# A change to a kernel

A Trainium2 kernel in raw Bass. Each change is traced through the code before it is run; then its result is given, and at the end why.

## The inputs

The reference program's inputs, by name, type and shape:

~~~text
L0_attn_x: float32 [8, 512, 128]
L0_attn_wq: float32 [128, 128]
L0_attn_bq: float32 [128]
L0_attn_wk: float32 [128, 128]
L0_attn_bk: float32 [128]
L0_attn_wv: float32 [128, 128]
L0_attn_bv: float32 [128]
L0_attn_wp: float32 [128, 128]
L0_attn_bp: float32 [128]
L0_ffn_weight: float32 [128, 128]
L0_ffn_bias: float32 [128]
~~~

## The kernel

This version passes the check below. Parts that the changes do not touch are left out, as marked.

~~~python
from contextlib import ExitStack
import numpy as np
import concourse.bass as bass
from concourse import mybir
F32 = mybir.dt.float32
F32R = mybir.dt.float32r
BF16 = mybir.dt.bfloat16
U32 = mybir.dt.uint32
ALU = mybir.AluOpType
ACT = mybir.ActivationFunctionType
X = mybir.AxisListType.X
P = 128
# ... lines 13 to 15 left out
LN_EPS = 1e-5
N_HEAD = 16
MAGIC = 1.5 * 2.0 ** 20
# ... lines 19 to 25 stand in the diff
    NP = H // 2
    NG = H // 4
    SLOTS = 10
    NB = C // BLOCK
    VW = 32
# ... lines 31 to 33 left out
    with ExitStack() as ctx:
        def sb(name, shape, dt=F32):
            return ctx.enter_context(nc.sbuf_tensor(name, shape, dt))
        def ps(name, shape):
            return ctx.enter_context(nc.psum_tensor(name, shape, F32))
        def sem(name):
            return ctx.enter_context(nc.semaphore(name))
        tab = sb("tab", [P, 2 * T + 2 * P])
        cos, sin = tab[:, 0:T], tab[:, T:2 * T]
        ident = tab[:, 2 * T:2 * T + P]
# ... lines 44 to 51 stand in the diff
        half4 = sb("half4", [P, NT])
# ... lines 53 to 60 stand in the diff
        qs = [sb(f"qs{i}", [P, NP, T], F32R) for i in range(2)]
        ks = [sb(f"ks{i}", [P, NP, 2, T], F32R) for i in range(2)]
        val = [sb(f"val{i}", [P, NT, H, VW]) for i in range(2)]
        negmax = sb("negmax", [P, 2, 2, 2, NT])
        maxrow = sb("maxrow", [16, 2, P], F32R)
        prob = [sb(f"prob{i}", [P, SLOTS, T]) for i in range(2)]
# ... lines 67 to 85 left out
        x2 = sb("x2", [P, NT, P])
        max_ps = [ps(f"max_ps{i}", [P, T]) for i in range(3)]
        exp_ps = [ps(f"exp_ps{i}", [P, T]) for i in range(2)]
        val_ps = ps("val_ps", [P, T])
# ... lines 90 to 96 stand in the diff
        parts_out = [sem("q_parts_out"), sem("k_parts_out")]
        q_stacked = sem("q_stacked")
        k_stacked = sem("k_stacked")
        maxrow_in = sem("maxrow_in")
        stored = sem("stored")
        cleared_stacks = sem("cleared_stacks")
        ones_set = sem("ones_set")
        constants_set = sem("constants_set")
        masks_cast = sem("masks_cast")
# ... lines 106 to 111 stand in the diff
        max_full = sem("max_full")
        max_done = sem("max_done")
        exp_full = sem("exp_full")
# ... lines 115 to 142 left out
        nmr2_done = sem("nmr2_done")
        x2_done = sem("x2_done")
        block = ctx.enter_context(nc.Block())
        x_tiles = x.rearrange("b (i p) c -> b p i c", p=P)
        out_tiles = out.rearrange("b (i p) c -> b p i c", p=P)
        EXP_SCALE = float(np.float32(1.0 / np.sqrt(D)))
# ... lines 149 to 172 stand in the diff
            return not is_at(b, B - 2, B - 1)
        def misc_order(b):
            first, last = is_at(b, 0), is_at(b, B - 1)
            order = []
            for (g, k), what in MISC:
                if what in FRONT and not has_front(b) or last and (what == "v" or what == "max" and g == NG - 1):
                    continue
                if what == "linear" and is_at(b, 1):
                    continue
                if first and (what in BACK or what == "y" and g == 0):
                    if what == "y_back":
                        order.append(((g, k), "weights"))
                    continue
                order.append(((g, k), what))
            return order
# ... lines 188 to 196 stand in the diff
            def emptied(self, eng):
                eng.wait_ge(self.free, self.before + 1)
# ... lines 199 to 226 stand in the diff
                sp.dma_start(qs[par][64 * s + 32:64 * s + 33, 2 * g:2 * g + 2, :].bitcast(F32),
                             maxrow[8 * s:8 * s + 8, g % 2, :].bitcast(F32)).then_inc(maxrow_in, 16)
        def load_residual(sp, b):
            if not (is_at(b, 0)):
                sp.wait_ge(mv1_done, b)
# ... lines 232 to 243 stand in the diff
                if isinstance(f, int) and f < 2:
                    sp.wait_ge(cleared_stacks, 3 * (f + 1))
                else:
                    sp.wait_ge(exp_full, NG * SLOTS * (f - 1))
            sp.wait_ge(parts_out[which], PARTS_OUT[which] * (f + 1))
            for s in range(2):
                for r in range(2):
                    rows = slice(64 * s + 16 * r, 64 * s + 16 * r + 16)
                    part = r if which == 0 else 0
                    src = dram[part:part + 2, :, NP * s:NP * s + NP, :].rearrange("r d p t -> (r d) p t")
                    if which == 0:
                        sp.dma_start(qs[par][rows, :, :].bitcast(F32), src).then_inc(q_stacked, 16)
                    else:
                        sp.dma_start(ks[par][rows, :, s, :].bitcast(F32), src).then_inc(k_stacked, 16)
                if which == 0:
                    m = 64 * s + 32
                    sp.dma_start(qs[par][m:m + 1, :, :].bitcast(F32),
                                 ks[par][m + 8:m + 9, :, s, :].bitcast(F32)).then_inc(q_stacked, 16)
        def stack_ones(sp, par):
            sp.wait_ge(ones_set, 1)
# ... lines 264 to 306 stand in the diff
                body(i, 0)
                body(i + 1, 1)
            body(B - 2, 0)
            body(B - 1, 1)
# ... lines 311 to 317 stand in the diff
                use.take(pe)
# ... lines 319 to 331 stand in the diff
                    last = nc.tensor.matmul(use.ps[:, i * P:(i + 1) * P], source[:, i * P:(i + 1) * P],
                                            weights, start=True, stop=True)
                last.then_inc(use.full, 1)
# ... lines 335 to 340 stand in the diff
                if not (isinstance(n, int) and n < ago):
                    pe.wait_ge(max_done, n - ago + 1)
                if u < 4:
                    parts = [(u, 3, 0)]
                    diagonal, mask = bank[:, 3 * P:T], causal_bf[:, 0, :]
# ... lines 346 to 360 left out
            def softmax_bank(b, g, k, par):
                n = NG * SLOTS * b + SLOTS * g + k
                if k == 0:
                    pe.wait_ge(maxrow_in, 32 * (NG * b + g + 1))
# ... lines 365 to 372 left out
                for c, j, at in parts:
                    p, s = head(g, c)
                    last = nc.tensor.matmul(exp_ps[k % 2][:, at:at + T - j * P],
                                            ks[par][:, p, s, j * P:(j + 1) * P],
                                            qs[par][:, p, j * P:T], start=True, stop=True)
                last.then_inc(exp_full, 1)
            def value_part(b, g, j, par):
# ... lines 380 to 383 left out
                for c in range(4):
# ... lines 385 to 392 left out
                    last = nc.tensor.matmul(val_ps[32 * c:32 * c + VW, j * P:T],
                                            val[par][:, j, 4 * g + c, :], pr, start=j == 0, stop=j == 2,
                                            skip_group_check=True)
                if j == 2:
                    last.then_inc(val_full, 1)
            def turn_max(b, g, use):
                pe.wait_ge(max_done, SLOTS * (NG * b + g + 1))
                use.take(pe)
                nc.tensor.transpose(use.ps[0:16, 0:P], negmax[:, g % 2, :, :, :].rearrange("p s q i -> p (s q i)"),
                                    ident).then_inc(use.full, 1)
            def turn_y(b, g, use):
                pe.wait_ge(y_copied, NG * b + g + 1)
# ... lines 405 to 414 left out
            def linear(use, turned):
                turned.emptied(pe)
                token_rows(use, backT, fwT[:, :])
            def turn_weights(use):
                pe.wait_ge(fw_step, 12)
# ... lines 420 to 439 stand in the diff
                first = is_at(b, 0)
                order = dict(misc_order(b))
                for g in range(NG):
                    for k in range(SLOTS):
# ... lines 444 to 448 left out
                        if k in (0, 2, 4, 6) and not (first and g == 0):
# ... lines 450 to 452 left out
                            else:
                                value_part(b, g - 1, j, par)
                        what = order.get((g, k))
                        if what == "max":
                            turn_max(*((b, g + 1) if g < NG - 1 else (b + 1, 0)), misc_use(b, what, g))
# ... lines 458 to 469 stand in the diff
                            turn_y_back(misc_use(b, "y_back"), misc_use(b, "y", 0))
                        if what == "project":
                            project_out(misc_use(b, "project"), misc_use(b, "y_back"))
                        if what == "xd":
# ... lines 474 to 489 left out
            turn_xd(B - 1, TAIL["xd"])
            linear(TAIL["linear"], TAIL["xd"])
        @block.scalar
        def _(act):
# ... lines 494 to 503 stand in the diff
                use.filled(act)
                if not (is_at(b, 0) and g == 0):
                    act.wait_ge(maxrow_in, 32 * n)
                nc.scalar.activation(maxrow[:, g % 2, :], use.ps[0:16, 0:P], ACT.Copy).then_inc(use.free, 1)
            def exponentials(b, g, k):
                n = NG * SLOTS * b + SLOTS * g + k
                act.wait_ge(exp_full, n + 1)
                if k == 0 and not (is_at(b, 0) and g < 2):
                    act.wait_ge(val_full, NG * b + g - 1)
                nc.scalar.activation(prob[g % 2][:, k, :], exp_ps[k % 2][:, :], ACT.Exp,
                                     scale=EXP_SCALE).then_inc(exp_done, 1)
            def copy_y(b, g):
                n = NG * b + g
                act.wait_ge(val_full, n + 1)
                nc.scalar.activation(y_raw[:, g % 2, :], val_ps[:, :], ACT.Copy).then_inc(y_copied, 1)
            def norm(b, which, h, i, ready, done):
                if i == 0:
                    act.wait_ge(ready, b + 1)
                one = nc.scalar.activation(h[:, i, :], h[:, i, :], ACT.Identity,
                                           bias=nmr[:, which, i:i + 1], scale=rstd[:, which, i:i + 1])
                if i == NT - 1:
                    one.then_inc(done, 1)
            act.dma_start(tab[:, 2 * T:], tables[:, 2 * T:]).then_inc(first_in, 16)
# ... lines 527 to 541 stand in the diff
                    for k in range(SLOTS):
                        exponentials(b, g, k)
                        if order.get((g, k)) == "max":
                            if g < NG - 1:
                                max_rows(b, g + 1, misc_use(b, "max", g))
                            else:
                                max_rows(b + 1, 0, misc_use(b, "max", g))
# ... lines 549 to 556 stand in the diff
                                split_hi(b + 2, 1)
                        if is_at(b, 0):
                            if (g, k) == ACT_AT["y_back"]:
                                copy_misc(misc_use(b, "y_back"), fwT[:, :], P)
# ... lines 561 to 582 left out
            copy_misc(TAIL["xd"], backT[:, :])
            for i in range(NT):
                norm(B - 1, 1, x2, i, nmr2_done, x2_done)
        @block.vector
# ... lines 587 to 604 stand in the diff
                V.tensor_tensor(val[par][:, :, :, 0:D],
                                use.ps[:, :].rearrange("p (i h d) -> p i h d", i=NT, d=D), bias,
                                ALU.add).then_inc(use.free, 1)
            def row_maxima(b, g, u):
                dve.wait_ge(max_full, SLOTS * NG * b + SLOTS * g + u + 1)
                bank, _ = max_bank(g, u)
# ... lines 611 to 613 left out
                if u < 4:
                    p, h = u // 2, u % 2
                    reduce(nm[:, h, p, 3:4], bank[:, :]).then_inc(max_done, 1)
                elif u < 8:
                    p, h = (u - 4) // 2, u % 2
                    reduce(nm[:, h, p, 2:3], bank[:, 0:3 * P])
                    reduce(nm[:, h, p, 0:1], bank[:, 3 * P:T]).then_inc(max_done, 1)
# ... lines 621 to 623 left out
            def norm_y(b, g, use):
                use.filled(dve)
                src = use.ps[:, :].rearrange("p (i c w) -> p i c w", i=NT, w=VW)
                V.reciprocal(rden[:, :, :], src[:, :, :, D]).then_inc(rden_set, 1)
                dve.wait_ge(rden_set, NG * b + g + 1)
                r = rden[:, :, :].rearrange("p i (c a) -> p i c a", a=1).broadcast_to([P, NT, 4, D])
                V.tensor_tensor(y_tok[:, :, 4 * g:4 * g + 4, :], src[:, :, :, 0:D], r, ALU.mult)\
                    .then_inc(use.free, 1)
# ... lines 632 to 639 stand in the diff
                use.emptied(dve)
                for i in range(NT):
                    last = V.bn_stats(stats[:, which, i, :], h[:, i, :])
                last.then_inc(st_done, 1)
            def moments(b, which, st_done, mv_done):
                ready = b + 1
                if not isinstance(b, int):
                    dve.reg_mov(ready_reg, ready)
                    ready = dve.snap(ready_reg)
                dve.wait_ge(first_in, 16)
                dve.wait_ge(st_done, ready)
                for i in range(NT):
                    last = V.bn_aggr(mv[:, which, i, :], stats[:, which, i, :])
                last.then_inc(mv_done, 1)
            def shift(b, which, rstd_done, done):
                dve.wait_ge(rstd_done, b + 1)
                V.scalar_tensor_tensor(nmr[:, which, :], mv[:, which, :, 0], -1.0, rstd[:, which, :],
                                       ALU.mult, ALU.mult).then_inc(done, 1)
            def block_scales(b):
# ... lines 659 to 665 left out
                V.reciprocal(mxi[:, :], mxs[:, :]).then_inc(mxi_done, 1)
            def binades(b):
# ... lines 668 to 670 left out
            def magic(b):
# ... lines 672 to 675 left out
            def lower(b):
# ... lines 677 to 679 left out
            def quantize_weights():
# ... lines 681 to 695 left out
                step(9, V.scalar_tensor_tensor(o, m, MAGIC_ODD, a, ALU.mult, ALU.add))
                step(10, V.scalar_tensor_tensor(o, m, -MAGIC_ODD, o, ALU.mult, ALU.add))
                step(11, V.tensor_tensor(o, o, r, ALU.min))
                step(12, V.tensor_tensor(o, o, spread(scl), ALU.mult))
# ... lines 700 to 711 stand in the diff
            for u in range(SLOTS):
                row_maxima(0, 1, u)
            def body(b, par):
                first, last = is_at(b, 0), is_at(b, B - 1)
                order = dict(misc_order(b))
                for g in range(NG):
                    for k in range(SLOTS):
                        if g < 2:
                            row_maxima(b, g + 2, k)
                        elif not last:
                            row_maxima(b + 1, g - 2, k)
# ... lines 723 to 731 stand in the diff
                            add_residual(b - 1, misc_use(b, "project"), x1, x_res, xb_done)
                        if what == "linear":
                            add_residual(b - 2, misc_use(b, "linear"), x2, x1_bias, x1b_done)
# ... lines 735 to 777 left out
            row_stats(B - 1, TAIL["linear"], 1, x2, st2_done)
            moments(B - 1, 1, st2_done, mv2_done)
            shift(B - 1, 1, rstd2_done, nmr2_done)
        @block.gpsimd
# ... lines 782 to 796 stand in the diff
                if not isinstance(n, int):
                    gp.reg_mov(ready_reg, ready)
                    ready = gp.snap(ready_reg)
                gp.wait_ge(masks_cast, 3)
                gp.wait_ge(exp_done, ready)
                pr = prob[g % 2]
                if m < 2:
                    at, pattern = pr[:, 2 * m:2 * m + 2, 0:P], [[0, 2], [1, P]]
                elif m < 4:
                    at, pattern = pr[:, 2 * m:2 * m + 2, 0:2 * P], [[0, 2], [0, 2], [1, P]]
                else:
                    at = pr[:, 8:10, :].rearrange("p j (w c) -> p (j w) c", c=2 * P)[:, :, 0:P]
# ... lines 809 to 811 left out
            def bias_residual(b):
                gp.wait_ge(res_loaded, 16 * (b + 1))
                if not (is_at(b, 0)):
                    gp.wait_ge(mv1_done, b)
                bias = brow[:, 1, :].rearrange("p (a c) -> p a c", a=1).broadcast_to([P, NT, P])
                G.tensor_tensor(x_res[:, :, :], x_res[:, :, :], bias, ALU.add).then_inc(xb_done, 1)
            def deviation(b, which, ready, mid, done):
                gp.wait_ge(ready, b + 1)
                G.tensor_tensor(vpe[:, which, :], mv[:, which, :, 1], eps4[:, :], ALU.add).then_inc(mid, 1)
                gp.wait_ge(mid, b + 1)
                G.tensor_tensor(rstd[:, which, :], vpe[:, which, :], half4[:, :], ALU.pow).then_inc(done, 1)
            def over_scales(b):
                gp.wait_ge(mxi_done, b + 1)
                inv = mxi[:, :].rearrange("p (n a) -> p n a", a=1).broadcast_to([P, NT * NB, BLOCK])
                G.tensor_tensor(xq[:, :, :], x1[:, :, :].rearrange("p i (n c) -> p (i n) c", c=BLOCK), inv,
                                ALU.mult).then_inc(xq_done, 1)
            def bias_x1(b):
                gp.wait_ge(x1_done, b + 1)
                if not (is_at(b, 0)):
                    gp.wait_ge(mv2_done, b)
                bias = brow[:, 2, :].rearrange("p (a c) -> p a c", a=1).broadcast_to([P, NT, P])
                G.tensor_tensor(x1_bias[:, :, :], x1[:, :, :], bias, ALU.add).then_inc(x1b_done, 1)
            def round_add(b, odd):
                gp.wait_ge(mag_done, b + 1)
                G.tensor_tensor(rnd[:, odd, :, :], xq[:, :, :], mag[:, odd, :, :], ALU.add).then_inc(add_done, 1)
            def round_sub(b, odd):
                gp.wait_ge(add_done, 2 * b + 1 + odd)
                G.tensor_tensor(rnd[:, odd, :, :], rnd[:, odd, :, :], mag[:, odd, :, :], ALU.subtract)\
                    .then_inc(rnd_done if odd else even_done, 1)
            def dequantize(b):
                gp.wait_ge(min_done, b + 1)
                s = mxs[:, :].rearrange("p (n a) -> p n a", a=1).broadcast_to([P, NT * NB, BLOCK])
                G.tensor_tensor(rnd[:, 1, :, :], rnd[:, 0, :, :], s, ALU.mult).then_inc(xd_done, 1)
            G.memset(qs[0][:, :, :].bitcast(F32), 0.0).then_inc(cleared_stacks, 1)
# ... lines 846 to 852 stand in the diff
            gp.wait_ge(first_in, 16 * N_FIRST)
# ... lines 854 to 867 stand in the diff
            def body(b, par):
                for g in range(NG):
                    for k in range(SLOTS):
                        if k % 2 == 1:
# ... lines 872 to 884 stand in the diff
                            if (g, k) == POOL_AT["deviation1"]:
                                deviation(b - 1, 0, mv1_done, vpe1_done, rstd1_done)
                            if (g, k) == POOL_AT["over_scales"]:
                                over_scales(b - 1)
# ... lines 889 to 920 left out
def constants(T, C):
    D = C // N_HEAD
    half = D // 2
    i = np.arange(half, dtype=np.float32)
# ... lines 925 to 933 stand in the diff
def kernel(L0_attn_x, L0_attn_wq, L0_attn_bq, L0_attn_wk, L0_attn_bk, L0_attn_wv, L0_attn_bv, L0_attn_wp,
           L0_attn_bp, L0_ffn_weight, L0_ffn_bias):
    import concourse.bacc as bacc
    from concourse.bass_utils import run_bass_kernel_spmd
# ... lines 938 to 954 stand in the diff
           for n, a in arrays.items()]
    out = nc.dram_tensor("y", (B, T, C), F32, kind="ExternalOutput").ap()
    build_layer(nc, *aps, out)
    r = run_bass_kernel_spmd(nc, [arrays], core_ids=[0])
    return r.results[0]["y"]
~~~

## The check

Each version is built for the chip and then run in the instruction-level simulator with its race detector on. The run must end, and the outputs must be finite and agree with the reference within bounds. A version can fail by a data race, a semaphore race, a deadlock, NaN or inf, wrong values, a read of memory that it has not written, or a refusal by the build. The simulator fills memory that was never written with NaN and refuses most reads of bytes that still belong to an earlier tile. The race detector takes semaphore waits and drains, with what follows from them, as order. Queue order serves between TensorE's matmuls and transposes, except in the row-tile case below; on another engine it does not order a compute instruction's write after an earlier compute instruction's read, whatever the distance. It also counts as data races, when nothing orders them, two engines on one PSUM bank and 32-partition quadrant, reads included; two matmuls from different row tiles of one tiling mode into one bank and quadrant; and two Pool instructions in which different Q7 cores both read or both write the same 16 partitions, the cores being counted from each operand's start partition. A wait on an engine's compute instruction covers its earlier compute instructions. Most reads of SBUF or PSUM bytes last written under another tensor's name are refused, padding included.

## Change 1, to the kernel above

~~~diff
--- before.py
+++ after.py
@@ -19,7 +19,7 @@
 MAGIC_ODD = MAGIC + 0.125
 EXPONENT_BITS = 0x7F800000
 NEG = -3.0e38
-def build_layer(nc, x, proj_wT, ffn_w, bias_cols, bias_rows, tables, out):
+def build_layer(nc, x, xT_in, proj_wT, ffn_w, bias_cols, bias_rows, tables, out):
     B, T, C = x.shape
     H, D = N_HEAD, C // N_HEAD
     NT = T // P
@@ -44,8 +44,8 @@
         causal = tab[:, 2 * T + P:2 * T + 2 * P]
         ident_bf = sb("ident_bf", [P, P], BF16)
         causal_bf = sb("causal_bf", [P, 2, P], BF16)
-        wT = sb("wT", [P, 6, P])
-        WQ, WQS, WK, WKS, WV, WO = range(6)
+        wT = sb("wT", [P, 4, P])
+        WQ, WK, WV, WO = range(4)
         bcol = sb("bcol", [P, 4])
         brow = sb("brow", [P, 3, P])
         eps4 = sb("eps4", [P, NT])
@@ -53,8 +53,7 @@
         fw = sb("fw", [P, NB, BLOCK])
         fw_s = sb("fw_s", [P, 4, NB])
         fwT = sb("fwT", [P, P])
-        x_in = sb("x_in", [P, NT, P])
-        xT = sb("xT", [P, T])
+        xT = [sb(f"xT{i}", [P, T]) for i in range(2)]
         rot_a = sb("rot_a", [P, 2, T])
         rot_b = sb("rot_b", [P, 2, T])
         part_hi = sb("part_hi", [P, 2, T], F32R)
@@ -90,7 +89,7 @@
         misc_ps = [ps(f"misc{i}", [P, T]) for i in range(2)]
         first_in = sem("first_in")
         const_in = sem("const_in")
-        ones_in = sem("ones_in")
+        ones_in = [sem(f"ones_in{i}") for i in range(2)]
         fw_in = sem("fw_in")
         x_loaded = sem("x_loaded")
         res_loaded = sem("res_loaded")
@@ -106,6 +105,8 @@
         fw_step = sem("fw_step")
         misc_full = [sem(f"misc_full{i}") for i in range(2)]
         misc_free = [sem(f"misc_free{i}") for i in range(2)]
+        swapped = sem("swapped")
+        sine_done = sem("sine_done")
         rotated = sem("rotated")
         hi_done = sem("hi_done")
         lo_done = sem("lo_done")
@@ -149,24 +150,24 @@
         N_FIRST, N_CONST = 3, 3
         PARTS_OUT = (16 * 3, 16 * 2)
         Q_STACKED, K_STACKED = 16 * 6, 16 * 4
-        MISC = [((0, 1), "linear"), ((0, 3), "max"), ((0, 7), "v"), ((0, 9), "y"),
-                ((1, 1), "y_back"), ((1, 3), "max"), ((1, 5), "project"), ((1, 7), "xT"), ((1, 9), "y"),
-                ((2, 1), "q"), ((2, 3), "max"), ((2, 5), "q_swap"), ((2, 7), "k"), ((2, 9), "y"),
-                ((3, 1), "k_swap"), ((3, 3), "max"), ((3, 8), "xd"), ((3, 9), "y")]
-        ACT_AT = {"y_back": (1, 1), "xT": (1, 8), "q_hi": (2, 9), "k_hi": (3, 5), "xd": (3, 8),
-                  "norm1": [(2, 0), (2, 1), (2, 2), (2, 3)], "norm2": [(0, 8), (0, 9), (1, 0), (1, 2)]}
-        DVE_AT = {"stats2": (0, 3), "moments2": (0, 4), "shift2": (0, 8),
-                  "stats1": (1, 6), "moments1": (1, 7), "shift1": (2, 0), "block_scales": (2, 4),
-                  "binades": (2, 6), "magic": (2, 8), "lower": (3, 4)}
-        POOL_AT = {"deviation2": (0, 6), "bias1": (1, 2), "deviation1": (1, 8), "over_scales": (2, 4),
-                   "q_sum": (2, 6), "add_even": (2, 8), "add_odd": (2, 9), "sub_even": (3, 0),
-                   "sub_odd": (3, 2), "q_lo": (3, 3), "k_sum": (3, 4), "dequantize": (3, 5),
-                   "k_lo": (3, 6), "bias2": (3, 8)}
-        FRONT = ["xT", "q", "q_swap", "k", "k_swap"]
+        MISC = [((0, 1), "linear"), ((0, 3), "max"), ((0, 5), "q"), ((0, 7), "v"), ((0, 9), "y"),
+                ((1, 1), "y_back"), ((1, 3), "max"), ((1, 5), "project"), ((1, 7), "k"), ((1, 9), "y"),
+                ((2, 3), "max"), ((2, 9), "y"),
+                ((3, 3), "max"), ((3, 8), "xd"), ((3, 9), "y")]
+        ACT_AT = {"q_swap": (0, 5), "k_swap": (1, 7), "y_back": (1, 1), "q_hi": (1, 4), "k_hi": (2, 5),
+                  "xd": (3, 8), "norm1": [(2, 0), (2, 1), (2, 2), (2, 3)],
+                  "norm2": [(0, 8), (0, 9), (1, 0), (1, 2)]}
+        DVE_AT = {"stats2": (0, 3), "moments2": (0, 4), "q_cos": (0, 6), "q_sin": (0, 7),
+                  "shift2": (0, 8), "stats1": (1, 6), "moments1": (1, 7), "k_cos": (1, 8),
+                  "k_sin": (2, 1), "shift1": (2, 0), "block_scales": (2, 4), "binades": (2, 6),
+                  "magic": (2, 8), "lower": (3, 3)}
+        POOL_AT = {"deviation2": (0, 6), "q_sum": (1, 0), "bias1": (1, 2), "q_lo": (1, 6),
+                   "deviation1": (1, 8), "k_sum": (2, 2), "over_scales": (2, 4), "k_lo": (2, 6),
+                   "add_even": (2, 8), "add_odd": (2, 9), "sub_even": (3, 0), "sub_odd": (3, 2),
+                   "dequantize": (3, 4), "bias2": (3, 6)}
+        FRONT = ["q", "k"]
         BACK = ["y_back", "project", "xd", "linear"]
-        N_BEFORE = 2 * len(FRONT) + 2
         FIRST_LOOPED, END_LOOPED = 2, B - 3
-        assert len(MISC) % 2 == 0
         def is_at(b, *ns):
             return isinstance(b, int) and b in ns
         def has_front(b):
@@ -188,9 +189,9 @@
         def place(what, g=None):
             return [at for at, w in MISC if w == what and g in (None, at[0])][0]
         class Use:
-            def __init__(self, at, batches=0):
+            def __init__(self, at, before):
                 self.bank, self.ps = at % 2, misc_ps[at % 2]
-                self.before = at // 2 + batches * (len(MISC) // 2)
+                self.before = at // 2 + before[at % 2]
                 self.full, self.free = misc_full[self.bank], misc_free[self.bank]
             def filled(self, eng):
                 eng.wait_ge(self.full, self.before + 1)
@@ -199,28 +200,30 @@
             def take(self, eng):
                 if not (isinstance(self.before, int) and self.before == 0):
                     eng.wait_ge(self.free, self.before)
+        BEFORE = {what: Use(i, (0, 0)) for i, what in enumerate(["q0", "k0", "v", "q1", "k1", "max"])}
+        def uses_before(b):
+            counts = [len(BEFORE)] + [len(misc_order(a)) for a in range(b)]
+            return [sum((n + 1 - bank) // 2 for n in counts) for bank in range(2)]
         def misc_use(b, what, g=None):
-            at = [w if p == place(what, g) else None for p, w in misc_order(b)]
-            at = [i for i, w in enumerate(at) if w is not None][0]
+            at = [place_at for place_at, _ in misc_order(b)].index(place(what, g))
             if isinstance(b, int):
-                return Use(N_BEFORE + sum(len(misc_order(a)) for a in range(b)) + at)
-            looped = N_BEFORE + sum(len(misc_order(a)) for a in range(FIRST_LOOPED))
-            return Use(looped + at, b - FIRST_LOOPED)
-        N_ALL = N_BEFORE + sum(len(misc_order(b)) for b in range(B))
-        TAIL = {what: Use(N_ALL + i)
+                return Use(at, uses_before(b))
+            looped = uses_before(FIRST_LOOPED)
+            return Use(at, [looped[bank] + (b - FIRST_LOOPED) * ((len(MISC) + 1 - bank) // 2) for bank in range(2)])
+        TAIL = {what: Use(i, uses_before(B))
                 for i, what in enumerate(["linear_before", "y", "y_back", "project", "xd", "linear"])}
-        BEFORE = [{what: Use(6 * f + i) for i, what in enumerate(FRONT)} for f in range(2)]
-        BEFORE_V, BEFORE_MAX = Use(5), Use(N_BEFORE - 1)
         def max_bank(g, u):
             m = SLOTS * (g % 2) + u
             before = [j for j in range(m - 2 * SLOTS, m) if (j % (2 * SLOTS)) % 3 == m % 3][-1]
             return max_ps[m % 3], m - before
         def head(g, c):
             return 2 * g + c // 2, c % 2
-        def load_x(sp, f, use=None):
-            if use is not None:
-                use.filled(sp)
-            sp.dma_start(x_in[:, :, :], x_tiles[f]).then_inc(x_loaded, 16)
+        def load_x(sp, f, par, use):
+            src = xT_in[f]
+            if not isinstance(f, int):
+                src = xT_in[sp.snap(f)]
+            use.filled(sp)
+            sp.dma_start(xT[par][:, :], src).then_inc(x_loaded, 16)
         def send_max_rows(sp, b, g, use, par):
             use.emptied(sp)
             for s in range(2):
@@ -232,12 +235,12 @@
             sp.dma_start(x_res[:, :, :], x_tiles[b]).then_inc(res_loaded, 16)
         def write_parts(sp, f, which):
             dram = (q_dram, k_dram)[which]
-            if is_at(f, 1):
-                sp.wait_ge((q_stacked, k_stacked)[which], (Q_STACKED, K_STACKED)[which])
+            if not is_at(f, 0):
+                sp.wait_ge((q_stacked, k_stacked)[which], (Q_STACKED, K_STACKED)[which] * f)
             sp.wait_ge(lo_done, 2 * f + 1 + which)
             for part, src in enumerate((part_hi[:, which, :].bitcast(F32), rot_b[:, which, :],
                                         part_hi[:, which, :].bitcast(F32))[:3 - which]):
-                sp.dma_start(dram[part].rearrange("d h t -> h d t"), src).then_inc(parts_out[which], 16)
+                sp.dma_start(dram[part].rearrange("d h t -> (d h) t"), src).then_inc(parts_out[which], 16)
         def stack(sp, f, par, which):
             dram = (q_dram, k_dram)[which]
             if which == 0:
@@ -264,43 +267,43 @@
             sp.wait_ge(cleared_stacks, 3 * (par + 1))
             for s in range(2):
                 m = 64 * s + 32
-                sp.dma_start(ks[par][m:m + 1, :, s, :].bitcast(F32), prob[0][0:NP, 0, :]).then_inc(ones_in, 16)
+                sp.dma_start(ks[par][m:m + 1, :, s, :].bitcast(F32), prob[0][0:NP, 0, :]).then_inc(ones_in[par], 16)
         def store(sp, b):
             sp.wait_ge(x2_done, b + 1)
             sp.dma_start(out_tiles[b], x2[:, :, :]).then_inc(stored, 16)
         @block.sync
         def _(sp):
-            load_x(sp, 0)
+            sp.dma_start(xT[0][:, :], xT_in[0]).then_inc(first_in, 16)
             sp.dma_start(wT[:, :, :], proj_wT).then_inc(first_in, 16)
             sp.dma_start(tab[:, 0:2 * T], tables[:, 0:2 * T]).then_inc(const_in, 16)
-            load_x(sp, 1, BEFORE[0]["xT"])
+            sp.dma_start(xT[1][:, :], xT_in[1]).then_inc(x_loaded, 16)
             write_parts(sp, 0, 0)
             stack(sp, 0, 0, 0)
+            stack_ones(sp, 0)
             write_parts(sp, 1, 0)
-            stack_ones(sp, 0)
             write_parts(sp, 1, 1)
             stack_ones(sp, 1)
-            send_max_rows(sp, 0, 0, BEFORE_MAX, 0)
+            send_max_rows(sp, 0, 0, BEFORE["max"], 0)
             def body(b, par):
+                if has_front(b):
+                    load_x(sp, b + 2, par, BEFORE["v"] if is_at(b, 0) else misc_use(b - 1, "v"))
                 if not is_at(b, B - 1):
                     stack(sp, b + 1, 1 - par, 0)
                 send_max_rows(sp, b, 1, misc_use(b, "max", 0), par)
                 if not is_at(b, 0):
                     load_residual(sp, b - 1)
-                if has_front(b):
-                    load_x(sp, b + 2, misc_use(b - 1, "xT") if not is_at(b, 0) else BEFORE[1]["xT"])
                 if not is_at(b, B - 1):
                     stack(sp, b + 1, 1 - par, 1)
                 send_max_rows(sp, b, 2, misc_use(b, "max", 1), par)
+                if has_front(b):
+                    write_parts(sp, b + 2, 0)
                 if not is_at(b, 0, 1):
                     store(sp, b - 2)
                 send_max_rows(sp, b, 3, misc_use(b, "max", 2), par)
                 if has_front(b):
-                    write_parts(sp, b + 2, 0)
+                    write_parts(sp, b + 2, 1)
                 if not is_at(b, B - 1):
                     send_max_rows(sp, b + 1, 0, misc_use(b, "max", 3), 1 - par)
-                if has_front(b):
-                    write_parts(sp, b + 2, 1)
             body(0, 0)
             body(1, 1)
             with sp.Fori(FIRST_LOOPED, END_LOOPED, 2) as i:
@@ -311,7 +314,15 @@
             load_residual(sp, B - 1)
             store(sp, B - 2)
             store(sp, B - 1)
-            sp.wait_ge(stored, 16 * B)
+            sp.wait_ge(stored, 16 * B + 1)
+        def rotate_sum(eng, f, which):
+            eng.wait_ge(sine_done, 2 * f + 1 + which)
+            eng.tensor_tensor(rot_a[:, which, :], rot_a[:, which, :], rot_b[:, which, :], ALU.add)\
+                .then_inc(rotated, 1)
+        def split_lo(eng, f, which):
+            eng.wait_ge(hi_done, 2 * f + 1 + which)
+            eng.tensor_tensor(rot_b[:, which, :], rot_a[:, which, :], part_hi[:, which, :].bitcast(F32),
+                              ALU.subtract).then_inc(lo_done, 1)
         @block.tensor
         def _(pe):
             def transposes(use, src):
@@ -319,13 +330,12 @@
                 for i in range(NT):
                     last = nc.tensor.transpose(use.ps[:, i * P:(i + 1) * P], src(i), ident)
                 last.then_inc(use.full, 1)
-            def turn_x(f, use):
-                pe.wait_ge(x_loaded, 16 * (f + 1))
-                transposes(use, lambda i: x_in[:, i, :])
-            def project_front(use, w, turned):
-                turned.emptied(pe)
+            def project_front(f, use, w, par):
+                if not is_at(f, 0):
+                    pe.wait_ge(x_loaded, 16 * f)
                 use.take(pe)
-                nc.tensor.matmul(use.ps[:, :], wT[:, w, :], xT[:, :], start=True, stop=True).then_inc(use.full, 1)
+                nc.tensor.matmul(use.ps[:, :], wT[:, w, :], xT[par][:, :], start=True, stop=True)\
+                    .then_inc(use.full, 1)
             def token_rows(use, source, weights):
                 use.take(pe)
                 for i in range(NT):
@@ -335,6 +345,8 @@
             def score_unit(b, g, u, par):
                 n = SLOTS * NG * b + SLOTS * g + u
                 bank, ago = max_bank(g, u)
+                if u == 0 and g == 0 and is_at(b, 1):
+                    pe.wait_ge(ones_in[1], 16 * 2)
                 if u == 0:
                     pe.wait_ge(q_stacked, Q_STACKED * (b + 1))
                     pe.wait_ge(k_stacked, K_STACKED * (b + 1))
@@ -420,20 +432,17 @@
                 use.take(pe)
                 nc.tensor.transpose(use.ps[:, 0:P], fw_t[:, 3, :, :].rearrange("p n c -> p (n c)"),
                                     ident).then_inc(use.full, 1)
-            def fronts(f, uses):
-                for what, w in (("q", WQ), ("q_swap", WQS), ("k", WK), ("k_swap", WKS)):
-                    project_front(uses[what], w, uses["xT"])
             pe.wait_ge(first_in, 16 * N_FIRST)
-            turn_x(0, BEFORE[0]["xT"])
-            fronts(0, BEFORE[0])
-            token_rows(BEFORE_V, xT, wT[:, WV, :])
-            turn_x(1, BEFORE[1]["xT"])
-            fronts(1, BEFORE[1])
+            project_front(0, BEFORE["q0"], WQ, 0)
+            project_front(0, BEFORE["k0"], WK, 0)
+            token_rows(BEFORE["v"], xT[0], wT[:, WV, :])
+            project_front(1, BEFORE["q1"], WQ, 1)
+            project_front(1, BEFORE["k1"], WK, 1)
             pe.wait_ge(masks_cast, 3)
-            pe.wait_ge(ones_in, 16 * 4)
+            pe.wait_ge(ones_in[0], 16 * 2)
             for u in range(SLOTS):
                 score_unit(0, 0, u, 0)
-            turn_max(0, 0, BEFORE_MAX)
+            turn_max(0, 0, BEFORE["max"])
             for u in range(SLOTS):
                 score_unit(0, 1, u, 0)
             def body(b, par):
@@ -458,12 +467,9 @@
                         if what == "y":
                             turn_y(*((b, g - 1) if g > 0 else (b - 1, NG - 1)), misc_use(b, what, g))
                         if what == "v":
-                            token_rows(misc_use(b, "v"), xT, wT[:, WV, :])
-                        if what == "xT":
-                            turn_x(b + 2, misc_use(b, "xT"))
-                        if what in ("q", "q_swap", "k", "k_swap"):
-                            w = {"q": WQ, "q_swap": WQS, "k": WK, "k_swap": WKS}[what]
-                            project_front(misc_use(b, what), w, misc_use(b, "xT"))
+                            token_rows(misc_use(b, "v"), xT[1 - par], wT[:, WV, :])
+                        if what in ("q", "k"):
+                            project_front(b + 2, misc_use(b, what), WQ if what == "q" else WK, par)
                         if what == "weights":
                             turn_weights(misc_use(b, "y_back"))
                         if what == "y_back":
@@ -494,10 +500,15 @@
             def copy_misc(use, dst, width=T):
                 use.filled(act)
                 nc.scalar.activation(dst, use.ps[:, 0:width], ACT.Copy).then_inc(use.free, 1)
+            def swap(f, use, which):
+                use.filled(act)
+                if not is_at(f, 0):
+                    act.wait_ge(parts_out[which], PARTS_OUT[which] * f)
+                for to, at in ((0, 64), (64, 0)):
+                    last = nc.scalar.activation(rot_b[to:to + 64, which, :], use.ps[at:at + 64, :], ACT.Copy)
+                last.then_inc(swapped, 1)
             def split_hi(f, which):
                 act.wait_ge(rotated, 2 * f + 1 + which)
-                if not (is_at(f, 0)):
-                    act.wait_ge(parts_out[which], PARTS_OUT[which] * f)
                 nc.scalar.activation(part_hi[:, which, :], rot_a[:, which, :], ACT.Copy).then_inc(hi_done, 1)
             def max_rows(b, g, use):
                 n = NG * b + g
@@ -527,15 +538,17 @@
             act.dma_start(bcol[:, :], bias_cols).then_inc(first_in, 16)
             act.dma_start(brow[:, :, :], bias_rows).then_inc(const_in, 16)
             act.dma_start(fw[:, :, :], ffn_w.rearrange("o (n c) -> o n c", c=BLOCK)).then_inc(const_in, 16)
-            copy_misc(BEFORE[0]["xT"], xT[:, :])
+            swap(0, BEFORE["q0"], 0)
+            swap(0, BEFORE["k0"], 1)
             split_hi(0, 0)
             split_hi(0, 1)
             write_parts(act, 0, 1)
             stack(act, 0, 0, 1)
-            copy_misc(BEFORE[1]["xT"], xT[:, :])
+            swap(1, BEFORE["q1"], 0)
+            swap(1, BEFORE["k1"], 1)
             split_hi(1, 0)
             split_hi(1, 1)
-            max_rows(0, 0, BEFORE_MAX)
+            max_rows(0, 0, BEFORE["max"])
             def body(b, par):
                 order = dict(misc_order(b))
                 for g in range(NG):
@@ -549,8 +562,10 @@
                         if k == 7 and not (is_at(b, 0) and g == 0):
                             copy_y(*((b, g - 1) if g > 0 else (b - 1, NG - 1)))
                         if has_front(b):
-                            if (g, k) == ACT_AT["xT"]:
-                                copy_misc(misc_use(b, "xT"), xT[:, :])
+                            if (g, k) == ACT_AT["q_swap"]:
+                                swap(b + 2, misc_use(b, "q"), 0)
+                            if (g, k) == ACT_AT["k_swap"]:
+                                swap(b + 2, misc_use(b, "k"), 1)
                             if (g, k) == ACT_AT["q_hi"]:
                                 split_hi(b + 2, 0)
                             if (g, k) == ACT_AT["k_hi"]:
@@ -587,18 +602,20 @@
         def _(dve):
             V = nc.vector
             ready_reg = dve.alloc_register("stats_ready")
-            def rotate_part(f, use, which, sine):
-                use.filled(dve)
-                if not (is_at(f, 0)):
-                    dve.wait_ge(parts_out[which], PARTS_OUT[which] * f)
-                dst = (rot_b if sine else rot_a)[:, which, :]
-                w = 2 * which + sine
-                V.scalar_tensor_tensor(dst, use.ps[:, :], bcol[:, w:w + 1], sin if sine else cos,
+            def rotate_cos(f, use, which):
+                dve.wait_ge(swapped, 2 * f + 1 + which)
+                w = 2 * which
+                V.scalar_tensor_tensor(rot_a[:, which, :], use.ps[:, :], bcol[:, w:w + 1], cos,
                                        ALU.add, ALU.mult).then_inc(use.free, 1)
+            def rotate_sin(f, which):
+                dve.wait_ge(swapped, 2 * f + 1 + which)
+                w = 2 * which + 1
+                V.scalar_tensor_tensor(rot_b[:, which, :], rot_b[:, which, :], bcol[:, w:w + 1], sin,
+                                       ALU.add, ALU.mult).then_inc(sine_done, 1)
             def set_values(f, use, par):
                 use.filled(dve)
                 if isinstance(f, int) and f < 2:
-                    dve.wait_ge(constants_set, 3)
+                    dve.wait_ge(constants_set, 2)
                 else:
                     dve.wait_ge(val_full, NG * (f - 1))
                 bias = brow[:, 0, :].rearrange("p (a h d) -> p a h d", a=1, d=D).broadcast_to([P, NT, H, D])
@@ -632,8 +649,8 @@
             def add_residual(b, use, h, other, other_ready):
                 use.filled(dve)
                 dve.wait_ge(other_ready, b + 1)
-                if h is x2 and not is_at(b, 0):
-                    dve.wait_ge(stored, 16 * b)
+                if h is x2:
+                    dve.wait_ge(stored, 16 * b + 1)
                 V.tensor_tensor(h[:, :, :], use.ps[:, :].rearrange("p (i c) -> p i c", i=NT), other[:, :, :],
                                 ALU.add).then_inc(use.free, 1)
             def row_stats(b, use, which, h, st_done):
@@ -700,12 +717,16 @@
             V.memset(ks[0][:, :, 0, :].bitcast(F32), 0.0).then_inc(cleared_stacks, 1)
             dve.wait_ge(first_in, 16 * N_FIRST)
             dve.wait_ge(const_in, 16 * N_CONST)
-            def rotations(f, uses):
-                for w, what in enumerate(("q", "q_swap", "k", "k_swap")):
-                    rotate_part(f, uses[what], w // 2, w % 2)
-            rotations(0, BEFORE[0])
-            set_values(0, BEFORE_V, 0)
-            rotations(1, BEFORE[1])
+            for which, use in enumerate((BEFORE["q0"], BEFORE["k0"])):
+                rotate_cos(0, use, which)
+                rotate_sin(0, which)
+                rotate_sum(dve, 0, which)
+            split_lo(dve, 0, 0)
+            split_lo(dve, 0, 1)
+            set_values(0, BEFORE["v"], 0)
+            for which, use in enumerate((BEFORE["q1"], BEFORE["k1"])):
+                rotate_cos(1, use, which)
+                rotate_sin(1, which)
             quantize_weights()
             for u in range(SLOTS):
                 row_maxima(0, 0, u)
@@ -723,9 +744,12 @@
                         what = order.get((g, k))
                         if what == "y":
                             norm_y(*((b, g - 1) if g > 0 else (b - 1, NG - 1)), misc_use(b, "y", g))
-                        if what in ("q", "q_swap", "k", "k_swap"):
-                            w = ("q", "q_swap", "k", "k_swap").index(what)
-                            rotate_part(b + 2, misc_use(b, what), w // 2, w % 2)
+                        if has_front(b):
+                            for which, name in enumerate("qk"):
+                                if (g, k) == DVE_AT[name + "_cos"]:
+                                    rotate_cos(b + 2, misc_use(b, name), which)
+                                if (g, k) == DVE_AT[name + "_sin"]:
+                                    rotate_sin(b + 2, which)
                         if what == "v":
                             set_values(b + 1, misc_use(b, "v"), 1 - par)
                         if what == "project":
@@ -782,15 +806,6 @@
         def _(gp):
             G = nc.gpsimd
             ready_reg = gp.alloc_register("mask_ready")
-            def rotate_sum(f, which, plain, swapped):
-                plain.emptied(gp)
-                swapped.emptied(gp)
-                G.tensor_tensor(rot_a[:, which, :], rot_a[:, which, :], rot_b[:, which, :], ALU.add)\
-                    .then_inc(rotated, 1)
-            def split_lo(f, which):
-                gp.wait_ge(hi_done, 2 * f + 1 + which)
-                G.tensor_tensor(rot_b[:, which, :], rot_a[:, which, :], part_hi[:, which, :].bitcast(F32),
-                                ALU.subtract).then_inc(lo_done, 1)
             def mask(b, g, m):
                 n = NG * SLOTS * b + SLOTS * g
                 ready = n + 2 * m + 2
@@ -846,7 +861,7 @@
             G.memset(ks[0][:, :, 1, :].bitcast(F32), 0.0).then_inc(cleared_stacks, 1)
             G.memset(prob[0][0:NP, 0, :], 1.0).then_inc(ones_set, 1)
             G.memset(eps4[:, :], LN_EPS).then_inc(constants_set, 1)
-            G.memset(half4[:, :], -0.5).then_inc(constants_set, 1)
+            G.memset(half4[:, :], -0.5).then_inc(stored, 1)
             for v in val:
                 last = G.memset(v[:, :, :, D:VW], 1.0)
             last.then_inc(constants_set, 1)
@@ -854,14 +869,10 @@
             G.tensor_copy(ident_bf[:, :], ident).then_inc(masks_cast, 1)
             for w in range(2):
                 G.tensor_copy(causal_bf[:, w, :], causal).then_inc(masks_cast, 1)
-            rotate_sum(0, 0, BEFORE[0]["q"], BEFORE[0]["q_swap"])
-            split_lo(0, 0)
-            rotate_sum(0, 1, BEFORE[0]["k"], BEFORE[0]["k_swap"])
-            split_lo(0, 1)
-            rotate_sum(1, 0, BEFORE[1]["q"], BEFORE[1]["q_swap"])
-            rotate_sum(1, 1, BEFORE[1]["k"], BEFORE[1]["k_swap"])
-            split_lo(1, 0)
-            split_lo(1, 1)
+            rotate_sum(gp, 1, 0)
+            rotate_sum(gp, 1, 1)
+            split_lo(gp, 1, 0)
+            split_lo(gp, 1, 1)
             for h in range(2):
                 G.memset(ks[1][:, :, h, :].bitcast(F32), 0.0).then_inc(cleared_stacks, 1)
             G.memset(qs[1][:, :, :].bitcast(F32), 0.0).then_inc(cleared_stacks, 1)
@@ -872,13 +883,13 @@
                             mask(b, g, k // 2)
                         if has_front(b):
                             if (g, k) == POOL_AT["q_sum"]:
-                                rotate_sum(b + 2, 0, misc_use(b, "q"), misc_use(b, "q_swap"))
+                                rotate_sum(gp, b + 2, 0)
                             if (g, k) == POOL_AT["k_sum"]:
-                                rotate_sum(b + 2, 1, misc_use(b, "k"), misc_use(b, "k_swap"))
+                                rotate_sum(gp, b + 2, 1)
                             if (g, k) == POOL_AT["q_lo"]:
-                                split_lo(b + 2, 0)
+                                split_lo(gp, b + 2, 0)
                             if (g, k) == POOL_AT["k_lo"]:
-                                split_lo(b + 2, 1)
+                                split_lo(gp, b + 2, 1)
                         if not is_at(b, 0):
                             if (g, k) == POOL_AT["bias1"]:
                                 bias_residual(b - 1)
@@ -925,9 +936,10 @@
     theta = (np.float32(1.0) / np.power(np.float32(10000.0), np.float32(2.0) * i / np.float32(D))).astype(np.float32)
     angle = np.arange(T, dtype=np.float32)[:, None] * theta[None, :]
     c, s = np.cos(angle).astype(np.float32), np.sin(angle).astype(np.float32)
-    d = np.arange(C) % D
-    cos = c[:, d // 2].T
-    sin = s[:, d // 2].T * np.where(d % 2 == 0, -1.0, 1.0).astype(np.float32)[:, None]
+    p = np.arange(C)
+    d2, odd = p % (C // 2) // N_HEAD, p // (C // 2)
+    cos = c[:, d2].T
+    sin = s[:, d2].T * np.where(odd == 0, -1.0, 1.0).astype(np.float32)[:, None]
     ident = np.eye(C, dtype=np.float32)
     causal = np.where(np.arange(C)[None, :] > np.arange(C)[:, None], np.float32(NEG), np.float32(0.0))
     return np.ascontiguousarray(np.concatenate([cos, sin, ident, causal], axis=1).astype(np.float32))
@@ -938,17 +950,18 @@
     x = np.ascontiguousarray(L0_attn_x)
     B, T, C = x.shape
     D = C // N_HEAD
-    o = np.arange(C)
-    order = ((o % 64) // D * 2 + o // 64) * D + o % D
+    p = np.arange(C)
+    head = 2 * (p % (N_HEAD // 2)) + p % N_HEAD // (N_HEAD // 2)
+    order = head * D + 2 * (p % (C // 2) // N_HEAD) + p // (C // 2)
     swapped = order ^ 1
     wq, wk, wv, wp = (np.asarray(w) for w in (L0_attn_wq, L0_attn_wk, L0_attn_wv, L0_attn_wp))
     bq, bk = np.asarray(L0_attn_bq), np.asarray(L0_attn_bk)
     proj = np.ascontiguousarray(np.stack(
-        [wq[order].T, wq[swapped].T, wk[order].T, wk[swapped].T, wv.T, wp.T], axis=1))
+        [wq[order].T, wk[order].T, wv.T, wp.T], axis=1))
     cols = np.ascontiguousarray(np.stack([bq[order], bq[swapped], bk[order], bk[swapped]], axis=1))
     rows = np.ascontiguousarray(np.broadcast_to(
         np.stack([np.asarray(L0_attn_bv), np.asarray(L0_attn_bp), np.asarray(L0_ffn_bias)])[None], (P, 3, C)))
-    arrays = {"x": x, "proj_wT": proj, "ffn_w": np.ascontiguousarray(L0_ffn_weight), "bias_cols": cols,
+    arrays = {"x": x, "xT": np.ascontiguousarray(x.transpose(0, 2, 1)), "proj_wT": proj, "ffn_w": np.ascontiguousarray(L0_ffn_weight), "bias_cols": cols,
               "bias_rows": rows, "tables": constants(T, C)}
     nc = bacc.Bacc("TRN2", target_bir_lowering=False, num_devices=1)
     aps = [nc.dram_tensor(n, a.shape, mybir.dt.from_np(a.dtype), kind="ExternalInput").ap()
~~~

### Trace

1. The diff in order.
- Signature: gains `xT_in`.
- Buffers: `wT` has 4 slabs, `x_in` goes, and `xT` becomes two buffers.
- Semaphores: `ones_in` becomes a pair, and `swapped` and `sine_done` are new.
- Tables: `MISC` has 15 entries, with new ACT/DVE/POOL slots.
- `Use`, `uses_before`, `misc_use`, `TAIL`, `BEFORE`: each batch restarts at misc bank 0.
- `load_x` takes pre-transposed x. `write_parts` waits for stacks at every f>0 and uses layout (d h).
- `stack_ones` increments `ones_in[par]`. The sync prologue and body are reordered, and the final wait is `16 * B + 1`.
- `rotate_sum` and `split_lo` take an engine.
- PE: `project_front`; the `ones_in[1]` wait moves into `score_unit`, and the prologue waits on `ones_in[0]` only.
- ACT: `swap`; `split_hi` loses its `parts_out` wait.
- DVE: `rotate_cos` and `rotate_sin`, `constants_set` 2, `stored` 16b+1.
- Pool: the `half4` memset increments `stored`. Host: new permutation, tables and arrays.

2. Misc counts. `BEFORE` gives q0, v, k1 to bank 0 and k0, q1, max to bank 1, so each bank has 3 uses. Batch 0 drops linear, v stays, y(0), project and xd drop, and y_back becomes weights: 11 entries. Batch 1 drops linear: 14. `uses_before(2)` is bank 0: 3+6+7=16, and bank 1: 3+5+7=15. A loop batch adds 8 and 7. These agree with `(len(MISC) + 1 - bank) // 2`.

3. Does `misc_use(b - 1, "v")` fail at i=2, where batch 1 lacks linear? The formula gives at=3, bank 1, before 1+15-7=9, so sync waits for full[1]>=10. Batch 1 really has max, q, v, y, so v is index 2 in bank 0. The tenth filling of bank 1 is y at index 3, later than v on TensorE, and a wait on it covers v. The load of f=4 into `xT[0]` is therefore after the last read of f=2. At i=4 the formula is exact.

4. xT loads. f=0 uses `first_in` and f=1 brings `x_loaded` to 16. The load of f=2 waits for `BEFORE["v"]`, which read `xT[0]`. PE waits for 16f before each q. The load of b+3 waits for v at (0,7), later than PE's q wait at (0,5), so two loads cannot fill each other's count.

5. Rotation, f=0. ACT swaps both halves into `rot_b` and raises `swapped` to 1. DVE then reads the bank in `rotate_cos`, so ACT and DVE reads are separated. `rotate_sin` raises `sine_done`, and the sum waits for it. `split_hi` waits for `rotated` 1, and `split_lo` for `hi_done` 1. For f=1, swap waits for `parts_out[0]>=48`; those DMAs follow `lo_done>=1`, so the old rot_a, rot_b and part_hi are no longer read. That wait also replaces the one removed from `split_hi`, because both are on ACT with swap first. For f=2 the counts are 5 and 6, in order q then k.

6. Can the mixed-engine `rotated` and `lo_done` meet a wait wrongly? Pool's first sum waits for `sine_done>=3`, after DVE's two sums. Pool's `split_lo` waits for `hi_done>=3`, which ACT raises only after `write_parts(act, 0, 1)` passed `lo_done>=2`. Increments 1, 2 and then 3, 4 are ordered.

7. `stored`. Pool adds 1, and stores add 16 each. At add_residual(0) the wait is 1, and store 0 needs `x2_done`, which comes later. At b=1 the wait is 17, the whole of what can exist. The wait for `constants_set` 2 is met only by the last `val` memset, which covers `half4`. The Trainium skill's DMA rules advise dedicating one semaphore, zero at first DMA use, and waiting for multiples of 16. This use departs from that advice, but the counts leave no ambiguous wait. Nothing printed shows a refusal.

8. Host layout. p = d·16 + h, so head slot h<8 is head 2h, else 2(h-8)+1, as `head` expects. Element 2·(p%64//16)+p//64 has its pair at p±64, which matches `swap`, `order ^ 1` and the sine sign. The array order x, xT, proj matches the signature.

9. `write_parts` for f=b+2 waits for 96(b+2) q increments. stack(b+1) is issued earlier in the same body, so no cycle. k at 64(b+2) likewise.

10. The ones rows. `stack_ones(sp, 1)` issues two DMAs whose source is `prob[0][0:NP, 0, :]`, each adding 16 to `ones_in[1]`. Who next writes those bytes? `exponentials(0, 0, 0)` writes `prob[0][:, 0, :]`, partitions 0-7 included. Formerly PE waited for `ones_in` 64 before its first score, so both sets of reads had ended before any softmax bank. Now the prologue has `pe.wait_ge(ones_in[0], 16 * 2)`, covering only par 0.

11. Is there another path? The only new wait on `ones_in[1]` is `if u == 0 and g == 0 and is_at(b, 1)` in `score_unit`. The scores of (1,0) belong to batch 0's later groups, matching `row_maxima(b + 1, g - 2, k)` from g=2. Exponentials (0,0,0) come at g=0, k=0, far earlier. That ACT instruction waits for `exp_full>=1`. Its guard on `val_full` is skipped at b=0, g<2. The softmax bank waits for `maxrow_in>=32`.

12. Does `maxrow_in` close it? `send_max_rows(sp, 0, 0, ...)` is issued after the ones DMAs, but sync waits only for the max bank to be emptied, never for `ones_in[1]`. The Trainium skill's DMA page says completion is not FIFO per issuing engine and gives the full completion semaphore as the order. The maxrow copy may finish while a ones copy is unfinished, if the ones copy uses engines that it does not. Lines 365 to 372 are unseen but unchanged, and cannot index the new pair. The read by DMA and the write by ACT are then likely unordered.

13. The destination side is sound: the ones in ks[1] are awaited before the scores of batch 1, and `ones_in[0]` before batch 0. Only the source `prob[0]` loses its wait on `ones_in`.

14. Weighing: counts, banks, layout and rotation hold. The fault met first is the write of `prob[0]` slot 0 by the first exponential against the par-1 ones DMAs still reading it. No wait on `ones_in[1]` gives this edge, so the forecast is a data race. Residual doubt is whether a later DMA's completion on the same queue is counted as order.

Verdict before the run: it fails with a data race (chance of passing: 17 in 100).

### Result

The version failed with a semaphore race.

~~~text
SemaphoreRace: PE (I-394) waits for semaphore $100 first_in >= 48, which can be met by SP (I-52) (incremented it to 16), Activation (I-3319) (incremented it to 32), SP (I-53) (incremented it to 48) and also by Activation (I-3319) (incremented it to 32), SP (I-53) (incremented it to 48), Activation (I-3320) (incremented it to 64): on hardware the wait may pass after either.
~~~

## Trying a fix

PE (I-394) waits for `first_in` >= 48, but SP (I-52), Activation (I-3319), SP (I-53) and Activation (I-3320) together raise it to 64. The fourth DMA comes from the change: `sp.dma_start(xT[0][:, :], xT_in[0]).then_inc(first_in, 16)` joins `wT`, the second part of `tab`, and `bcol`, while `N_FIRST` stays 3. Three completions can thus admit PE, DVE or Pool before the fourth load has landed. `N_FIRST` must be 4, which corrects all three engines; `const_in` still has three loads. Separately, the second pair of ones DMAs reads `prob[0]` with no wait on `ones_in[1]` before the first exponential overwrites it. ACT, the overwriting engine, can supply that wait and leave PE's shortened prologue wait alone.

~~~diff
--- before.py
+++ after.py
@@ -148,5 +148,5 @@
         out_tiles = out.rearrange("b (i p) c -> b p i c", p=P)
         EXP_SCALE = float(np.float32(1.0 / np.sqrt(D)))
-        N_FIRST, N_CONST = 3, 3
+        N_FIRST, N_CONST = 4, 3
         PARTS_OUT = (16 * 3, 16 * 2)
         Q_STACKED, K_STACKED = 16 * 6, 16 * 4
@@ -550,4 +550,5 @@
             split_hi(1, 1)
             max_rows(0, 0, BEFORE["max"])
+            act.wait_ge(ones_in[1], 16 * 2)
             def body(b, par):
                 order = dict(misc_order(b))
~~~

A wait for 64 needs all four `first_in` loads, so no subset can meet it. ACT's wait for 32 is the exact total of `ones_in[1]` and orders both source reads before any exponential. It adds no cycle: SP issues those DMAs before `send_max_rows(sp, 0, 0, ...)`, and that call depends on nothing after the new wait. The main risk is another fault in the large change that the early stop hid, in a left-out line or the mixed `stored` count. Chance of passing: 77 in 100.

The patched version failed with a data race.

~~~text
RaceCondition: Single-core race (core 0)
WRITE(ks0) without proper synchronization with prior op WRITE(ks0) which is Pool instruction #6, but this WRITE is only synchronized with Pool instructions through #4. The current op is SDMA packets on HWDGE queue of Activation (qActDynamicHW) engines 0,1,2,3,4,5,6,7,8,9,10,11,12,13,14,15 (#8 on engine 0).
Prior Instruction I-5721 :  PL Memset out=[dt.float32@ks0_set+512:[[8192, 128], [1024, 8], [1, 512]]] mode=Const constant=0  update:S[cleared_stacks]++1
Current Instruction I-3339 : ACT DMACopy out=[dt.float32@ks0_set+524800:[[8192, 16], [1024, 8], [1, 512]]] in=[dt.float32@k_parts_set+4096:[[8192, 16], [512, 8], [1, 512]]] queue=qActDynamicHW mode=Copy oob_is_err=True cce_op=AluOpType.bypass single_packet=False ant_dge_precooked=True  update:S[k_stacked]+=16
~~~

### A second try, on top of the first

The first fault is gone; the run now shows another that it hid. Pool I-5721 clears `ks[0]` half 1, and Activation DMA I-3339, from `stack(act, 0, 0, 1)`, writes K parts over the same bytes. In `stack`, only `which == 0` waits for `cleared_stacks`. Before the change Pool itself ran both f=0 `split_lo` calls after its memsets, so ACT's wait for `lo_done` >= 2 also covered the clearing. The change moved them to `split_lo(dve, 0, 0)` and `split_lo(dve, 0, 1)`; DVE now raises both counts with no order after that memset. ACT needs `cleared_stacks` >= 3 before this stack. SP's stacks of batch 1 already wait for 6 in the q call before the k call, so only ACT lacks the edge.

~~~diff
--- before.py
+++ after.py
@@ -544,4 +544,5 @@
             split_hi(0, 1)
             write_parts(act, 0, 1)
+            act.wait_ge(cleared_stacks, 3)
             stack(act, 0, 0, 1)
             swap(1, BEFORE["q1"], 0)
~~~

The first three clears are Pool's `qs[0]` and `ks[0]` half 1 and DVE's half 0. None depends on ACT's stack, so no deadlock follows. Pool's fourth clear comes after `sine_done` >= 3, hence after DVE's clear, so the count stays unambiguous. Other printed users of Pool's initial memsets wait for `ones_set`, `constants_set` or `cleared_stacks`. The remaining risk is a further lost order in a left-out line, or a later fault in the loop. Chance of passing: 77 in 100.

The patched version passed the check.

The run confirms that both reported faults are gone; the patched version was not run on a chip. The count and the `cleared_stacks` wait cure them. The `ones_in[1]` wait was never run alone and is not proven needed. Apart from the fourth load, for which PE, DVE and Pool now wait, the patch gives up only ACT's freedom to run ahead of the clears and the ones copies. Try 2's "Other printed users" is too wide: `deviation` reads `half4` after `mv1_done`, with DVE's `constants_set` wait before it.

## Why change 1 failed

The Trainium skill's DMA page gives the rule for the first fault: completion is not FIFO, and only the full count of a shared semaphore shows that every load has landed. Before the change the first x load raised `x_loaded`, so 48 on `first_in` meant all three of its loads.

The second fault follows from another rule: a wait on an engine's compute instruction covers that engine's earlier compute instructions, so moving an increment to another engine moves that cover too.

A chip can be harmed (not run). `project_front(0, BEFORE["q0"], WQ, 0)` could read `xT[0]` or `wT` too early, since for f=0 its only order after these loads was the wait for `first_in` >= 48. A clear that lands after the K parts would leave zeros in `ks[0]`.

The trace in hindsight. Step 4 went wrong first. "f=0 uses `first_in`" assumed that the wait covered the new load, and step 1 did not list `first_in` among the semaphores touched. Step 14's "counts, banks, layout and rotation hold" repeated that miss, and its "fault met first" was not the one that the run met.

Steps 5 and 6 followed the counts of `lo_done` through the move to DVE, but did not ask which earlier Pool work the old `lo_done` wait had covered. That question leads from `split_lo(dve, 0, 1)` to the `ks[0]` memset and `stack(act, 0, 0, 1)`.

Steps 10 to 12 forecast a data race on the source `prob[0]`. The runs leave it open: none reported it, and the wait that closes it was in from the first try on. For a source, a later packet's write comes after an earlier packet's read within one ring, while nothing is ordered across engines. Step 12 did not compare which engines the ones and maxrow copies use. The misc and `stored` counts in steps 2, 3 and 7 recount correctly.

To carry over. When a change moves a DMA's completion onto an existing semaphore, count all of that semaphore's increments again and compare the total with every constant that waits on it. When it moves an increment to another engine, list what the old engine did before it and check that each waiter that relied on that work still has an order after it.
